# A change to a kernel

A Trainium2 kernel in Tile. Each change is traced through the code before it is run; then its result is given, and at the end why.

## The inputs

From the reference program:

~~~python
kernel_name = 'mk_conv_preact_d2_conv_nchw768_ffd36f'
def setup_inputs(seed: int = 0):
    np.random.seed(seed)
    _w = jnp.asarray
    def _rec_inputs():
        import jax
        import jax.numpy as jnp
        _gk = jax.random.key(seed)
        x = -0.0001538 + 1 * jax.random.normal(jax.random.fold_in(_gk, 1), (8, 768, 32, 32), jnp.float32)
        return x
    x = _rec_inputs()
    def _L0_conv_setup():
        import jax, jax.numpy as jnp
        import numpy as np
        NUM_HEADS = 12
        key = jax.random.key(seed)
        k1, k2, k3 = jax.random.split(key, 3)
        B, C, H, W = (8, 768, 32, 32)
        x = jax.random.normal(k1, (B, C, H, W), dtype=jnp.float32)
        W_qkv = jax.random.normal(k2, (3 * C, C), dtype=jnp.float32) * C ** (-0.5)
        W_proj = jax.random.normal(k3, (C, C), dtype=jnp.float32) * C ** (-0.5)
        b_proj = jnp.zeros((C,), dtype=jnp.float32)
        return {'x': x, 'W_qkv': W_qkv, 'W_proj': W_proj, 'b_proj': b_proj}
    _L0_conv_all = _L0_conv_setup()
    _L0_conv_in = {k: v for k, v in _L0_conv_all.items() if k in ('W_qkv', 'W_proj', 'b_proj', )}
    del _L0_conv_all
    def _L1_conv_setup():
        import jax, jax.numpy as jnp
        import numpy as np
        K = 7
        PAD = K // 2
        EPS = 1e-12
        def _offsets():
            offs = []
            offs += [(i, i) for i in range(K)]
            offs += [(i, K // 2) for i in range(K)]
            offs += [(i, K - 1 - i) for i in range(K)]
            offs += [(K // 2, i) for i in range(K)]
            return offs
        key = jax.random.key(seed)
        k1, k2, k3 = jax.random.split(key, 3)
        B, C, H, W = (8, 768, 64, 64)
        OUT_C = 768
        feature = jax.random.normal(k1, (B, C, H, W), dtype=jnp.float32)
        conv_w = jax.random.normal(k2, (OUT_C, C + 4 * K), dtype=jnp.float32) * 0.02
        conv_b = jax.random.normal(k3, (OUT_C,), dtype=jnp.float32) * 0.02
        return {'feature': feature, 'conv_w': conv_w, 'conv_b': conv_b}
    _L1_conv_all = _L1_conv_setup()
    _L1_conv_in = {k: v for k, v in _L1_conv_all.items() if k in ('conv_w', 'conv_b', )}
    del _L1_conv_all
    return {
        "x": x,
        "L0_conv_W_qkv": _L0_conv_in["W_qkv"],
        "L0_conv_W_proj": _L0_conv_in["W_proj"],
        "L0_conv_b_proj": _L0_conv_in["b_proj"],
        "L1_conv_conv_w": _L1_conv_in["conv_w"],
        "L1_conv_conv_b": _L1_conv_in["conv_b"],
    }
~~~

## The kernel

This version passes the check below. Parts that the changes do not touch are left out, as marked.

~~~python
import concourse.bass as bass
import concourse.tile as tile
from concourse import bass_isa, mybir
from concourse._compat import with_exitstack
from concourse.masks import make_identity
F32 = mybir.dt.float32
AF = mybir.ActivationFunctionType
ALU = mybir.AluOpType
AX = mybir.AxisListType
PSUM = bass.MemoryType.PSUM
DRAM = bass.MemoryType.DRAM
P = 128
NB, C, H, W = 8, 768, 32, 32
N = H * W
J = C // P
NH, HD = 12, 64
HP = NH // 2
MT = N // P
HF = N // 2
GN_EPS = 1e-5
NORM_EPS2 = 1e-24
STEP = (33, 32, 31, 1)
RUNS = ((0, 0, 4), (31, -1, 3), (62, -2, 5), (93, -3, 7))
AHEAD_OF = [o for first, _, count in RUNS for o in range(first, first + count)][1:]
NA = len(AHEAD_OF)
PAD = 99
WIN = P + PAD
ROW = PAD + N + PAD
NCORR = 28
NCH = 2 * NA + 4
NROW = NA + 2
HH = NH // 2
JH = J // 2
KW = HH * HD
STEPS = 4
AHEAD, LAG = 3, 4
SUMMED = ((0, 2, 4, 5), (3, 4, 5))
KVBLOCKS = 5
TBLOCKS = 7
TAIL = 14.0
EXP, SUM, STEP_US = 1.08, 1.28, 1.92
KV_US, T_US, CORR_US = 1.95, 2.58, 0.86
BANK = {1: "x", 6: "x", 7: "x", 4: "x", 5: "y", 3: "y", 2: "z"}
FIRST, LAST = (1, 5, 2), (4, 3, 2)
PAIR = ((0, 1), (1, 1), (0, 5), (1, 5), (0, 6), (1, 6), (0, 3), (0, 7), (1, 7), (1, 3), (0, 4), (1, 4), (0, 2), (1, 2))
SINGLE = ((2, 1), (2, 5), (2, 2), (2, 6), (2, 3), (2, 7), (2, 4))
ORDER = (1, 5, 6, 3, 7, 4, 2)
def windows(ap, *dims):
    return bass.AP(tensor=ap.tensor, offset=ap.offset, ap=[list(d) for d in dims])
class Clock:
    def __init__(self):
        self.now, self.count, self.jobs = 0.0, 0, []
        self.act, self.rows, self.poll = 0.0, ([], []), lambda: None
        self.dve = 0.0
    def after(self, us, job):
        self.count += 1
        self.jobs.append((self.now + us, self.count, job))
    def after_dve(self, us, job):
        self.after(max(self.dve - self.now, 0.0) + us, job)
    def act_work(self, us, may, job, row=0):
        self.rows[row].append((us, may, job))
    def feed_act(self):
        while self.act <= self.now + 1.0:
            self.poll()
            firsts = [(row, row[0][1]()) for row in self.rows if row]
            can = [(max(at - self.act, 0.0) > 0.3, n) for n, (_, at) in enumerate(firsts) if at is not None]
            if not can:
                return
            row, at = firsts[min(can)[1]]
            us, _, job = row.pop(0)
            self.act = max(self.act, at, self.now - 2.0) + us
            job()
    def pass_time(self, us):
        until = self.now + us
        while True:
            self.feed_act()
            due = min(self.jobs, key=lambda j: j[:2], default=None)
            if due is None or due[0] > until:
                break
            self.jobs.remove(due)
            self.now = max(self.now, due[0])
            due[2]()
        self.now = until
        self.feed_act()
    def wait(self, *keys, ready):
        while not ready.issuperset(keys):
            self.pass_time(0.5)
    def settle(self):
        while self.jobs:
            self.pass_time(1.0)
class Vector:
    FIXED = {"tensor_tensor_reduce": 0.25, "bn_aggr": 0.4}
    PER_ELEMENT = {"reciprocal": 0.0062, "tensor_scalar": 0.0007, "memset": 0.0005}
    def __init__(self, engine, clock):
        self.engine, self.clock = engine, clock
    def __getattr__(self, name):
        def timed(*args, **kw):
            count = 1
            for ap in (kw.get("out", args[0] if args else None), kw.get("in_")):
                if ap is not None:
                    free = 1
                    for n in ap.shape[1:]:
                        free *= n
                    count = max(count, free)
            us = self.FIXED.get(name, 0.15) + self.PER_ELEMENT.get(name, 0.00104) * count
            self.clock.dve = max(self.clock.dve, self.clock.now) + us
            return getattr(self.engine, name)(*args, **kw)
        return timed
@with_exitstack
def two_layers(ctx, tc, x, wkv, wproj, bproj, wconv, wcorr, bconv, out):
    nc = tc.nc
    def pool(name, bufs, **kw):
        return ctx.enter_context(tc.tile_pool(name=name, bufs=bufs, **kw))
# ... lines 114 to 117 left out
    rdpool = pool("rdpool", 1)
# ... lines 119 to 121 left out
    wtpool = pool("wtpool", TBLOCKS)
# ... lines 123 to 137 left out
    clock = Clock()
    later = clock
    vector = Vector(nc.vector, clock)
    ready = set()
    def work(shape, name):
        return wk.tile(shape, F32, tag="wk", name=name)
    def other(shape, name):
        return smp.tile(shape, F32, tag="sm", name=name)
    def small(name):
        return other([P, 512], name)
    xv = x.rearrange("b (p j) n -> b p j n", j=J)
    ov = out.rearrange("b (p j) n -> b p j n", j=J)
    def image_tile(pl, tag, name):
        return pl.tile([P, J, N], F32, tag=tag, name=name)
    def load(t, src, *queues):
        for j in range(J):
            (queues or (nc.sync,))[j % max(len(queues), 1)].dma_start(out=t[:, j, :], in_=src[:, j, :])
        return t
    def act_copy(us, to, at):
        nc.scalar.copy(to, at)
        clock.act = max(clock.act, clock.now) + us
    def kv_block(half, row, col):
        at = col * C + half * KW
        return wkv[:, row * JH : (row + 1) * JH, at : at + KW]
    def t_block(kind, row, col):
        w, ins = (wproj, range(col, HP, 2)) if kind == "p" else (wconv, range(col * JH, (col + 1) * JH))
        return [w[:, k, row * JH : (row + 1) * JH, :] for k in ins]
    kv_sums = {(h, p): dconst.tile([P, JH, KW], F32, name=f"kvs{h}_{p}") for h in range(2) for p in (4, 5, 6, 7)}
    t_sums = {(k, p): dconst.tile([JH, P, JH, P], F32, name=f"ts{k}_{p}") for k in "pc" for p in ORDER}
    class WeightSums:
        def __init__(self, which, *queues):
            self.which = which
            flat = image_tile(fpool, "f", f"ws{which}").rearrange("p j n -> p (j n)")
            self.at = [flat[:, n * JH * KW : (n + 1) * JH * KW] for n in range(5)]
            for n in range(4):
                r, c = divmod(n, 2)
                queue = queues[n % len(queues)]
                if which in (0, 1):
                    queue.dma_start(out=self.at[n].rearrange("p (k m) -> p k m", k=JH), in_=kv_block(which, r, c))
                else:
                    for k, src in enumerate(t_block(which, r, c)):
                        to = self.at[n].rearrange("p (k i m) -> p k i m", k=JH, i=JH)
                        queue.dma_start(out=to[:, k, :, :], in_=src)
# ... lines 181 to 195 left out
        def step(self, engine, p, to, a, b, op, queue):
            engine.tensor_tensor(to, a, b, op)
            self.store(p, to, queue)
        def store(self, p, at, queue):
            if self.which in (0, 1):
                queue.dma_start(out=kv_sums[self.which, p], in_=at.rearrange("p (k m) -> p k m", k=JH))
            else:
                v = at.rearrange("p (k i m) -> p k i m", k=JH, i=JH)
                for i in range(JH):
                    queue.dma_start(out=t_sums[self.which, p][i], in_=v[:, :, i, :])
    class KvStream:
        def __init__(self):
            self.keys = [(b, h, d, p) for b in range(NB) for h in range(2) for d in range(2) for p in ORDER]
            self.loaded, self.tiles, self.gone = 0, {}, set()
        def fill(self):
            while self.loaded < len(self.keys):
                if self.loaded >= KVBLOCKS and self.keys[self.loaded - KVBLOCKS] not in self.gone:
                    return
                b, h, d, p = key = self.keys[self.loaded]
                t = kvpool.tile([P, JH, KW], F32, tag="kv", name=f"kv{b}_{h}_{d}_{p}")
                direct = {1: (0, 0), 3: (1, 1), 2: (1, 0)}
                nc.sync.dma_start(out=t, in_=kv_block(h, *direct[p]) if p in direct else kv_sums[h, p])
                self.tiles[key] = t
                self.loaded += 1
        def done(self, key):
            self.gone.add(key)
            del self.tiles[key]
            self.fill()
    class TStream:
        def __init__(self):
            self.keys = []
            for b in range(NB + 1):
                for kind in ["c"] * (b > 0) + ["p"] * (b < NB):
                    self.keys += [(kind, g, p) for g, p in PAIR + SINGLE]
            self.loaded, self.tiles = 0, []
        def fill(self):
            if self.loaded < len(self.keys):
                kind, g, p = self.keys[self.loaded]
                t = wtpool.tile([P, JH, P], F32, tag="wt", name=f"wt{self.loaded}")
                nc.sync.dma_start(out=t, in_=t_sums[kind, p][g])
                self.tiles.append(t)
                self.loaded += 1
        def take(self, kind, g, p):
            at = self.loaded - len(self.tiles)
            assert self.keys[at] == (kind, g, p)
            return self.tiles.pop(0)
    class Banks:
        def __init__(self):
            self.count, self.due, self.open, self.free = {"x": 0, "y": 0}, {}, {}, {}
        def finish(self, slot):
            job = self.due.pop(slot, None)
            if job:
                self.free[slot] = job()
        def product(self, g, p, us, width, pairs, taken):
            bank = BANK[p]
            of = "x" if bank == "x" else "y"
            if p in FIRST:
# ... lines 253 to 256 left out
                t = (xbank if of == "x" else ybank).tile([P, width], F32, tag=of, name=f"{bank}{self.count[of]}")
# ... lines 258 to 269 left out
    ident = const.tile([P, P], F32, name="ident")
    make_identity(nc, ident)
    group = const.tile([P, P // 4, 4], F32, name="group")
# ... lines 273 to 279 left out
    mask = const.tile([P, NA + 1], F32, name="mask")
    nc.gpsimd.memset(mask, 1.0)
    for q in range(0, P, W):
        at = 0
        for _, right, count in RUNS:
# ... lines 285 to 291 left out
    ones = const.tile([P, HD], F32, name="ones")
    nc.gpsimd.memset(ones, 1.0)
    neghalf = const.tile([P, 4], F32, name="neghalf")
    nc.gpsimd.memset(neghalf, -0.5)
    wcorr_sb = const.tile([P, J, P], F32, name="wcorr_sb")
    nc.gpsimd.memset(wcorr_sb, 0.0)
    cs = const.tile([P, 3, HF], F32, name="cs")
    nc.gpsimd.memset(cs, 0.0)
    bproj_sb = const.tile([P, J], F32, name="bproj_sb")
    bconv_sb = const.tile([P, J], F32, name="bconv_sb")
    nc.sync.dma_start(out=bproj_sb, in_=bproj)
    nc.sync.dma_start(out=bconv_sb, in_=bconv)
    rows = [dconst.tile([NROW, ROW], F32, name=f"rows{i}") for i in range(2)]
    windowed = [dconst.tile([MT, P, WIN], F32, name=f"windowed{i}") for i in range(2)]
    def load_corr_weights():
        zero = cs[0:NROW, 0, 0:PAD]
        for r in rows:
            nc.sync.dma_start(out=r[:, 0:PAD], in_=zero)
            nc.sync.dma_start(out=r[:, PAD + N : ROW], in_=zero)
        for line, step in enumerate(STEP):
            for j in (1, 2, 3):
                n, k = AHEAD_OF.index(step * j), 3 * line + j - 1
                nc.sync.dma_start(out=wcorr_sb[n : n + 1, :, :], in_=wcorr[k : k + 1, :, :])
                nc.sync.dma_start(out=wcorr_sb[NA + n : NA + n + 1, :, :], in_=wcorr[12 + k : 13 + k, :, :])
        nc.sync.dma_start(out=wcorr_sb[2 * NA : NCH, :, :], in_=wcorr[24:28, :, :])
    later.after(45.0, load_corr_weights)
    def gn_tile(name):
        return st.tile([P, 2 * J, 6], F32, tag="bn", bufs=2, name=name)
    def gn_stats(bn, t, j, hf):
        vector.bn_stats(out=bn[:, 2 * j + hf, :], in_=t[:, j, hf * HF : (hf + 1) * HF])
    class Norm:
        def __init__(self, bn, name):
            self.name = name
            self.mv = st.tile([P, 2], F32, tag="mv", bufs=2, name=f"mv{name}")
            vector.bn_aggr(out=self.mv, in_=bn)
        def means(self):
            name, mv = self.name, self.mv
            pm = small(f"pm{name}")
            nc.tensor.matmul(pm[:, 0:1], lhsT=group_m, rhs=mv[:, 0:1], start=True, stop=True)
            self.mean = st.tile([P, 1], F32, tag="mean", bufs=2, name=f"mean{name}")
            vector.tensor_copy(self.mean, pm[:, 0:1])
            d = st.tile([P, 1], F32, tag="d", name=f"d{name}")
            vector.tensor_tensor(d, mv[:, 0:1], self.mean, ALU.subtract)
            self.e = st.tile([P, 1], F32, tag="e", bufs=2, name=f"e{name}")
            vector.scalar_tensor_tensor(self.e, d, d, mv[:, 1:2], ALU.mult, ALU.add)
        def spreads(self):
            name = self.name
            pv = small(f"pv{name}")
            nc.tensor.matmul(pv[:, 0:1], lhsT=group_m, rhs=self.e, start=True, stop=True)
            ve = st.tile([P, 1], F32, tag="ve", name=f"ve{name}")
            vector.tensor_scalar(ve, pv[:, 0:1], GN_EPS, None, ALU.add)
            self.rstd = st.tile([P, 1], F32, tag="rstd", bufs=2, name=f"rstd{name}")
            nc.gpsimd.tensor_tensor(self.rstd, ve, neghalf[:, 0:1], ALU.pow)
        def apply(self, to, src, key, apart):
            def chunk(j):
                vector.tensor_scalar(to[:, j, :], src[:, j, :], self.mean, self.rstd, ALU.subtract, ALU.mult)
                if j + 1 < J:
                    later.after(apart, lambda: chunk(j + 1))
                else:
                    ready.add(key)
            chunk(0)
    def first_norm(b, xn, apart):
        bn = gn_tile(f"bn1_{b}")
        def stats(j):
            for hf in range(2):
                gn_stats(bn, xn, j, hf)
            if j + 1 < J:
                later.after(2 * apart, lambda: stats(j + 1))
            else:
                norm = Norm(bn, f"a{b}")
                later.after_dve(0.3, norm.means)
                later.after_dve(3.0, norm.spreads)
                later.after_dve(5.0, lambda: norm.apply(xn, xn, ("xn", b), apart))
        stats(0)
    def head_m2(bn, m2, name):
        d = st.tile([P, MT * HH], F32, tag="hd", name=f"hd{name}")
        s = st.tile([P, MT * HH], F32, tag="hs", name=f"hs{name}")
        by_tile = [a.rearrange("p (t h) -> p t h", h=HH) for a in (d, s)]
        vector.tensor_tensor(d, bn[:, :, 1], bn[:, :, 4], ALU.subtract)
        vector.tensor_tensor(s, bn[:, :, 2], bn[:, :, 5], ALU.add)
        vector.tensor_tensor(d, d, d, ALU.mult)
        vector.scalar_tensor_tensor(
            m2.rearrange("p h t -> p t h"), by_tile[0], float(HD // 4), by_tile[1], ALU.mult, ALU.add
        )
    def to_rows(cols, dr, name):
        pt = small(f"pt{name}")
        nc.tensor.transpose(pt[0 : MT * HH, 0:P], cols.rearrange("p h t -> p (h t)"), ident)
        rs = work([MT * HH, P], f"rs{name}")
        vector.tensor_copy(rs, pt[0 : MT * HH, 0:P])
        nc.sync.dma_start(out=dr.rearrange("h (t p) -> (h t) p", p=P), in_=rs)
    class KeysValues:
        def __init__(self, b, xn):
            self.b, self.xn = b, xn
            self.vt = [vopool.tile([P, MT, 2, HD], F32, tag="vo", name=f"v{b}_{hp}") for hp in range(HP)]
            self.nk, self.kdr, self.m2, self.vdr = [], [], [], []
            self.sums, self.part, self.bn = {}, {}, {}
        def units(self, half):
            out = []
            for d in range(2):
                for n, (q, p) in enumerate(PAIR):
                    out.append((KV_US, (), lambda d=d, n=n, q=q, p=p: self.unit(half, d, n, 2 * d + q, p)))
            return out
        def block(self, g, row, col):
            t = 2 * g + row
            return self.xn[:, col * JH : (col + 1) * JH, t * P : (t + 1) * P]
        def make_sums(self, half, gs):
            for g in gs:
                self.sums[g] = sumpool.tile([P, 4, JH, P], F32, tag="s", name=f"s{self.b}_{half}_{g}")
            a = {g: [self.block(g, r, c) for r in range(2) for c in range(2)] for g in gs}
            for g in gs:
                nc.gpsimd.tensor_tensor(self.sums[g][:, 0], a[g][2], a[g][3], ALU.add)
            for g in gs:
                nc.gpsimd.tensor_tensor(self.sums[g][:, 1], self.sums[g][:, 0], a[g][0], ALU.subtract)
            for g in gs:
                nc.gpsimd.tensor_tensor(self.sums[g][:, 3], a[g][1], self.sums[g][:, 1], ALU.subtract)
            for g in gs:
                nc.gpsimd.tensor_tensor(self.sums[g][:, 2], a[g][0], a[g][2], ALU.subtract)
        def unit(self, half, d, n, g, p):
            b = self.b
            if n == 0:
                self.make_sums(half, (2 * d, 2 * d + 1))
            s = self.sums[g]
            a = {1: self.block(g, 0, 0), 2: self.block(g, 0, 1), 4: self.block(g, 1, 1)}
            a.update({5: s[:, 0], 6: s[:, 1], 7: s[:, 2], 3: s[:, 3]})
            w = kv_stream.tiles[b, half, d, p]
            pairs = [(a[p][:, k, :], w[:, k, :]) for k in range(JH)]
            banks.product(g, p, KV_US, KW, pairs, lambda ps: self.take(half, g, p, ps))
            if p not in [q for _, q in PAIR[n + 1 :]]:
                kv_stream.done((b, half, d, p))
            if d == 1 and n == len(PAIR) - 1:
                later.after(KV_US + 0.5, lambda: later.after_dve(0.0, lambda: self.spread(half)))
        def stats(self, kind, half, t, src):
            if (kind, half) not in self.bn:
                self.bn[kind, half] = st.tile([P, MT * HH, 6], F32, tag=f"{kind}bn", name=f"{kind}bn{self.b}_{half}")
            for h in range(HH):
                vector.bn_stats(out=self.bn[kind, half][:, t * HH + h, :], in_=src(h))
        def take(self, half, g, p, ps):
            t = 2 * g + (p in (5, 7, 4))
            def copy(to, at):
                if half == 0:
                    act_copy(0.48 if p == 1 else 0.28, to, at)
                else:
                    vector.tensor_copy(to, at)
            if p == 1:
                self.part[g] = st.tile([P, KW], F32, tag="kpart", bufs=2, name=f"kp{self.b}_{half}_{g}")
                copy(self.part[g], ps)
            elif p == 2:
                part = self.part[g]
                vector.tensor_tensor(part, ps, part, ALU.add)
                self.stats("k", half, t, lambda h: part[:, h * HD : (h + 1) * HD])
            elif p == 4:
                self.stats("k", half, t, lambda h: ps[:, h * HD : (h + 1) * HD])
            else:
# ... lines 445 to 454 left out
        def spread(self, half):
            b = self.b
            name = f"{b}_{half}"
            km2 = st.tile([P, HH, MT], F32, tag="km2", bufs=2, name=f"km2{name}")
            head_m2(self.bn["k", half], km2, f"k{name}")
            top = st.tile([P, HH], F32, tag="top", name=f"top{name}")
            vector.tensor_reduce(top, km2, AX.X, ALU.max)
            most = st.tile([P, HH], F32, tag="most", name=f"most{name}")
            nc.gpsimd.partition_all_reduce(most, top, P, bass_isa.ReduceOp.max)
            m2 = st.tile([P, HH, MT], F32, tag="vm2", bufs=4, name=f"vm2{name}")
            head_m2(self.bn["v", half], m2, f"v{name}")
            nk = st.tile([P, HH, MT], F32, tag="nk", bufs=4, name=f"nk{name}")
            kdr, vdr = [dpool.tile([HH, N], F32, tag=f"{kind}dr", name=f"{kind}dr{name}") for kind in "kv"]
            for of, new in ((self.m2, m2), (self.nk, nk), (self.kdr, kdr), (self.vdr, vdr)):
                of.append(new)
            def values():
                to_rows(m2, vdr, f"v{name}")
                ready.add(("v", b, half))
            def keys():
                for h in range(HH):
                    vector.tensor_scalar(
                        nk[:, h, :], km2[:, h, :], most[:, h : h + 1], HD ** -0.5 / (HD - 1) ** 2,
                        ALU.subtract, ALU.mult,
                    )
                ready.add(("nk", b, half))
                if not set(SUMMED[b > 0]).issuperset(range(3 * half, 3 * half + 3)):
                    later.after_dve(0.5, rows)
            def rows():
                to_rows(nk, kdr, f"k{name}")
                ready.add(("k", b, half))
            later.after_dve(0.3, values)
            later.after_dve(1.5, keys)
    class Pair:
        def __init__(self, b, hp, kv, ot):
            half = hp // 3
            self.b, self.hp, self.half, self.vt, self.ot, self.kv = b, hp, half, kv.vt[hp], ot, kv
            self.summed = hp in SUMMED[b > 0]
            self.rows_at = {}
            self.over, self.spread_at, self.bk_free, self.out_at = False, None, False, None
            self.exs, self.bc, self.bk = {}, [], []
            self.passes = {"e": 0, "s": 0}
        def heads(self):
            return [(e, 2 * self.hp + e - HH * self.half) for e in range(2)]
        def rows(self, kind, e):
            pl, of = (bcpool, self.kv.vdr) if kind == "c" else (bkpool, self.kv.kdr)
            h = self.heads()[e][1]
            bc = pl.tile([P, N], F32, tag=f"b{kind}", name=f"b{kind}{self.b}_{self.hp}_{e}")
            nc.sync.dma_start(out=bc, in_=windows(of[self.half][h : h + 1, :], (0, P), (1, N)))
            (self.bc if kind == "c" else self.bk).append(bc)
            self.rows_at[kind, e] = clock.now + 6.0
        def exponentials(self, t):
            self.exs[t] = []
            for e, h in self.heads():
                ex = expool.tile([P, N], F32, tag="ex", name=f"ex{self.b}_{self.hp}_{e}_{t}")
                nc.scalar.activation(ex, self.bc[e], AF.Exp, scale=self.kv.nk[self.half][:, h, t : t + 1])
                self.exs[t].append(ex)
            self.passes["e"] += 1
        def denominators(self, t, e):
            if t == 0 and e == 0:
                self.sums = st.tile([P, 2, MT], F32, tag="sums", bufs=2, name=f"sums{self.b}_{self.hp}")
            h = self.heads()[e][1]
            junk = junkpool.tile([P, N], mybir.dt.bfloat16, tag="junk", name=f"junk{self.b}_{self.hp}_{e}_{t}")
# ... lines 517 to 524 left out
        def products(self, t):
            if t == 0:
                self.av = avp.tile([P, 2, HF], F32, tag="av", name=f"av{self.b}_{self.hp}")
# ... lines 528 to 534 left out
            if t == MT - 1:
                later.after(STEP_US + 0.2, self.evacuate)
            if self.summed:
                if t == 0:
                    self.acc = [bkpool.tile([P, N], F32, tag="bk", name=f"acc{self.b}_{self.hp}_{e}") for e in range(2)]
                for acc, ex in zip(self.acc, exs):
                    if t == 0:
                        vector.tensor_copy(acc, ex)
                    else:
                        vector.tensor_tensor(acc, acc, ex, ALU.add)
                if t == MT - 1:
                    later.after_dve(0.5, self.sum_up if self.hp < HP - 1 else self.sum_up_last)
            elif t == MT - 1:
                self.over = True
                self.try_finish()
        def evacuate(self):
            for hf in range(2):
                act_copy(0.55, self.ot[:, hf * HF : (hf + 1) * HF], self.av[:, hf, :])
            self.out_at = clock.act
        def sum_up(self):
            b, hp = self.b, self.hp
            den = other([P, HF], f"den{b}_{hp}")
            for e in range(2):
                for hf in range(2):
                    at = 2 * e + hf
                    nc.tensor.matmul(
                        den[at * 32 : (at + 1) * 32, :], lhsT=ones[:, 0:32], rhs=self.acc[e][:, hf * HF : (hf + 1) * HF],
                        start=True, stop=True,
                    )
            self.bk_free = True
            inv = st.tile([P, 2 * MT], F32, tag="inv", bufs=2, name=f"inv{b}_{hp}")
            dr = [dpool.tile([2, N], F32, tag=f"den{n}", name=f"den{n}_{b}_{hp}") for n in range(2)]
            def out():
                ds = denpool.tile([P, HF], F32, tag="den", name=f"ds{b}_{hp}")
                act_copy(0.55, ds, den)
                for at in range(4):
                    nc.sync.dma_start(
                        out=dr[0][at // 2 : at // 2 + 1, at % 2 * HF : (at % 2 + 1) * HF], in_=ds[32 * at : 32 * at + 1, :]
                    )
                later.after(6.0, spread)
            def spread():
                nc.sync.dma_start(out=inv, in_=dr[0].rearrange("e (p n) -> (e p) n", n=2 * MT))
                later.after(4.0, invert)
            def invert():
                vector.reciprocal(inv, inv)
                later.after_dve(0.2, to_rows)
            def to_rows():
                nc.sync.dma_start(out=dr[1].rearrange("e (p n) -> (e p) n", n=2 * MT), in_=inv)
                later.after(4.0, load)
            def load():
                self.load_inverses([dr[1][e : e + 1, :] for e in range(2)])
                later.after(6.0, self.finish)
            later.after(1.3, out)
        def load_inverses(self, rows):
            self.rd = rdpool.tile([P, N], F32, tag="rd", name=f"rd{self.b}_{self.hp}")
            for e in range(2):
                nc.sync.dma_start(out=self.rd[e * HD : (e + 1) * HD, :], in_=windows(rows[e], (0, HD), (1, N)))
        def sum_up_last(self):
            dens = []
            for hf in range(2):
                at = slice(hf * HF, (hf + 1) * HF)
                den = other([P, HF], f"den{self.b}_{self.hp}_{hf}")
                for e in range(2):
                    nc.tensor.matmul(
                        den[e * HD : (e + 1) * HD, :], lhsT=ones, rhs=self.acc[e][:, at], start=True, stop=True
                    )
                dens.append(den)
            self.rd = self.acc[0]
            for hf, den in enumerate(dens):
                vector.reciprocal(self.rd[:, hf * HF : (hf + 1) * HF], den)
            later.after_dve(0.0, self.finish)
        def invert(self):
            self.inv = st.tile([P, 2 * MT], F32, tag="inv", bufs=2, name=f"inv{self.b}_{self.hp}")
            vector.reciprocal(self.inv, self.sums.rearrange("p e t -> p (e t)"))
            later.after_dve(0.5, self.spread)
        def spread(self):
            b, hp = self.b, self.hp
            self.spread_at = clock.now
            self.try_finish()
            pt = small(f"it{b}_{hp}")
            nc.tensor.transpose(pt[0 : 2 * MT, 0:P], self.inv, ident)
            row = work([2 * MT, P], f"ir{b}_{hp}")
            vector.tensor_copy(row, pt[0 : 2 * MT, 0:P])
            dr = dpool.tile([2 * MT, P], F32, tag="inv", name=f"di{b}_{hp}")
            nc.sync.dma_start(out=dr, in_=row)
            later.after(4.0, lambda: self.load_inverses([dr[e * MT : e * MT + 1, :] for e in range(2)]))
        def try_finish(self):
            if self.over and self.spread_at is not None:
                later.after(max(STEP_US + 3.0, self.spread_at + 10.0 - clock.now), self.finish)
        def finish(self):
            vector.tensor_tensor(self.ot, self.ot, self.rd, ALU.mult)
            self.bk_free = True
            ready.add(("ot", self.b, self.hp))
    class Attention:
        def __init__(self, b, kv, ots):
            self.b = b
            self.pairs = [Pair(b, hp, kv, ots[hp]) for hp in range(HP)]
            self.made = self.done = self.summed = 0
            clock.poll = self.load_rows
            for pair in self.pairs:
                for t in range(MT):
                    self.exp_work(pair, t)
                for e in range(2):
                    for t in range(MT):
                        self.sum_work(pair, t, e)
        def sum_work(self, pair, t, e):
            if pair.summed:
                clock.act_work(0.0, lambda: 0.0, self.skip, 1)
            else:
                clock.act_work(
                    SUM, lambda: pair.rows_at.get(("k", e)), lambda: self.denominators(pair, t, e), 1
                )
        def skip(self):
            self.summed += 0.5
        def denominators(self, pair, t, e):
            pair.denominators(t, e)
            self.summed += 0.5
        def exp_work(self, pair, t):
            def may():
                if ("c", 1) not in pair.rows_at or self.made - self.done >= AHEAD or self.made - self.summed > LAG:
                    return None
                return max(pair.rows_at["c", 1], clock.now if self.made - self.done == AHEAD - 1 else 0.0)
            def job():
                pair.exponentials(t)
                self.made += 1
                self.exp_at = clock.act
            clock.act_work(2 * EXP, may, job)
        def load_rows(self):
            for hp, pair in enumerate(self.pairs):
                if not ready.issuperset((("v", self.b, pair.half), ("nk", self.b, pair.half))):
                    return
                before = self.pairs[hp - 1] if hp else None
                for e in range(2):
                    if ("c", e) not in pair.rows_at and (hp < 2 or self.pairs[hp - 2].passes["e"] == MT):
                        pair.rows("c", e)
                    if pair.summed or ("k", e) in pair.rows_at or ("k", self.b, pair.half) not in ready:
                        continue
                    if not hp or (before.bk_free if before.summed else before.passes["s"] >= MT * (e + 1)):
                        pair.rows("k", e)
        def over(self):
            return self.done == HP * MT
        def can_run(self):
            hp, t = divmod(self.done, MT)
            if t == 0 and hp:
                before = self.pairs[hp - 1]
                if before.out_at is None or clock.now < before.out_at:
                    return False
                if self.pairs[hp].summed and not before.bk_free:
                    return False
            return self.made >= self.done + AHEAD and self.exp_at <= clock.now + 1.0
        def run(self):
            hp, t0 = divmod(self.done, MT)
            for t in range(t0, t0 + STEPS):
                while t not in self.pairs[hp].exs:
                    clock.pass_time(0.25)
                self.pairs[hp].products(t)
                self.done += 1
                clock.pass_time(STEP_US)
    class Wide:
        def __init__(self, kind, name, acc, bias, operand, finished, more=None):
            self.kind, self.name, self.acc, self.bias = kind, name, acc, bias
            self.operand, self.finished, self.more = operand, finished, more
        def unit(self, g, p):
            w = t_stream.take(self.kind, g, p)
            pairs = [(w[:, k, :], self.operand(p, k)) for k in range(JH)]
            us = T_US
            if self.more and p in (2, 3, 7, 4):
                pairs.append(self.more(g + JH * (p in (7, 4)), p))
                us += CORR_US
            banks.product(g, p, us, HF, pairs, lambda ps: self.take(g, p, ps))
            t_stream.fill()
        def take(self, g, p, ps):
            i = g + (JH if p in (5, 7, 4) else 0)
            hf = 1 if p in (5, 6, 3, 7) else 0
            to = self.acc[:, i, hf * HF : (hf + 1) * HF]
            if p in (1, 5, 6, 4):
                vector.scalar_tensor_tensor(to, ps, self.bias[:, i : i + 1], to, ALU.add, ALU.add)
            else:
                vector.tensor_tensor(to, ps, to, ALU.add)
            if p in (2, 7, 3, 4):
                self.finished(i, hf)
            return clock.dve
        def units(self):
            return [(T_US, (), lambda g=g, p=p: self.unit(g, p)) for g, p in PAIR + SINGLE]
    class TokenSums:
        def __init__(self, name, low, high, third=None):
            self.low, self.high = low, high
            self.name = name
            self.third = third or [a[:, HF:] for a in low]
        def place(self, n):
            return sumpool.tile([P, JH, HF], F32, tag="s", name=f"t{n}{self.name}")
        def first(self):
            self.t1 = self.place(1)
            for k in range(JH):
                a = self.low[k]
                vector.tensor_tensor(self.t1[:, k, :], a[:, HF:], a[:, :HF], ALU.subtract)
        def second(self):
            self.t2 = self.place(2)
            for k in range(JH):
                vector.tensor_tensor(self.t2[:, k, :], self.high[k][:, HF:], self.t1[:, k, :], ALU.subtract)
        def thirds(self):
            for k in range(JH):
                vector.tensor_tensor(self.third[k], self.high[k][:, HF:], self.low[k][:, HF:], ALU.subtract)
        def fourth(self):
            self.t4 = self.place(4)
            for k in range(JH):
                vector.tensor_tensor(self.t4[:, k, :], self.high[k][:, :HF], self.t2[:, k, :], ALU.subtract)
        def operand(self, p, k):
            if p in (5, 6, 4):
                return getattr(self, {5: "t1", 6: "t2", 4: "t4"}[p])[:, k, :]
            return {
                1: self.low[k][:, :HF], 7: self.third[k], 3: self.high[k][:, HF:], 2: self.high[k][:, :HF]
            }[p]
    class Corr:
        def __init__(self, b, f):
            self.b, self.f = b, f
        def gram(self, t):
# ... lines 752 to 759 left out
            def out():
                win = winpool.tile([P, WIN], F32, tag="win", name=f"win{b}_{t}")
                if n < WIN:
                    vector.memset(win[:, n:WIN], 0.0)
                act_copy(0.4, win[:, :n], ps[:, :n])
                nc.sync.dma_start(out=windowed[b % 2][t], in_=win)
                if t % 4 == 3:
                    later.after(4.0, lambda: self.diagonals(t // 4))
            later.after(2.6, out)
        def diagonals(self, hf):
            b = self.b
            dd = st.tile([P, 4, NA + 1], F32, tag="dd", bufs=2, name=f"dd{b}_{hf}")
            at = 0
            for first, _, count in RUNS:
                nc.sync.dma_start(
                    out=dd[:, :, at : at + count],
                    in_=windows(windowed[b % 2][4 * hf, 0:1, first:], (WIN + 1, P), (P * WIN, 4), (1, count)),
                )
                at += count
            later.after(6.0, lambda: self.scale(hf, dd))
        def scale(self, hf, dd):
            b = self.b
            m = st.tile([P, 4], F32, tag="m", name=f"m{b}_{hf}")
            vector.tensor_scalar(m, dd[:, :, 0], NORM_EPS2, None, ALU.max)
            rn = st.tile([P, 4], F32, tag="rn", name=f"rn{b}_{hf}")
            nc.gpsimd.tensor_tensor(rn, m, neghalf, ALU.pow)
            def columns():
                dn = st.tile([P, 4, NROW], F32, tag="dn", name=f"dn{b}_{hf}")
                vector.tensor_copy(dn[:, :, 0], rn)
                for q in range(4):
                    vector.scalar_tensor_tensor(dn[:, q, 1:NROW], dd[:, q, :], rn[:, q : q + 1], mask, ALU.mult, ALU.mult)
                later.after_dve(0.7, lambda: to_dram(dn))
            def to_dram(dn):
                pt = small(f"ct{b}_{hf}")
                nc.tensor.transpose(pt[0 : 4 * NROW, 0:P], dn.rearrange("p q r -> p (q r)"), ident)
                cr = work([4 * NROW, P], f"cr{b}_{hf}")
                vector.tensor_copy(cr, pt[0 : 4 * NROW, 0:P])
                for q in range(4):
                    at = PAD + hf * HF + q * P
                    nc.sync.dma_start(out=rows[b % 2][:, at : at + P], in_=cr[q * NROW : (q + 1) * NROW, :])
                if hf == 1:
                    later.after(3.0, self.gather)
            later.after_dve(1.5, columns)
        def gather(self):
            b, r = self.b, rows[self.b % 2]
            u = cs.rearrange("p a n -> p (a n)")[0:NCH, 0:N]
            v = uvpool.tile([NCH, N], F32, tag="uv", name=f"v{b}")
# ... lines 807 to 819 left out
            def product():
                vector.tensor_tensor(u, u, v, ALU.mult)
                vector.tensor_tensor(cs[0:NCH, 2, :], cs[0:NCH, 0, :], cs[0:NCH, 1, :], ALU.subtract)
                later.after_dve(0.2, lambda: ready.add(("cs", b)))
            later.after(8.0, product)
    class Conv:
        def __init__(self, b, f, acc, after):
            self.b, self.f, self.acc, self.after = b, f, acc, after
            self.joined = b < NB - 1
            self.parts = {(i, hf, part) for i in range(J) for hf in range(2) for part in ("f" if self.joined else "fc")}
            self.sums = TokenSums(f"f{b}", [f[:, k, :] for k in range(JH)], [f[:, JH + k, :] for k in range(JH)])
        def start(self):
            if self.acc is None:
                self.acc = load(image_tile(xnpool, "xn", f"x1_{self.b}"), x1_dram[self.b])
            if self.b == NB - 1:
                self.sums.third = [expool.tile([P, N], F32, tag="ex", name=f"t3_{k}")[:, :HF] for k in range(JH)]
# ... lines 836 to 845 left out
        def thirds(self):
            self.sums.thirds()
            ready.add(("third", self.b))
            later.after_dve(3.0, self.fourth)
        def fourth(self):
            self.sums.fourth()
            ready.add(("fourth", self.b))
        def units(self):
            b = self.b
            need = {7: (("third", b),), 4: (("fourth", b),)}
            out = []
            for g, p in PAIR + SINGLE:
                keys, us = need.get(p, ()), T_US
                if self.joined and p in (2, 3, 7, 4):
                    keys, us = keys + (("cs", b),), us + CORR_US
                out.append((us, keys, lambda g=g, p=p: self.wide.unit(g, p)))
            return out
        def corr_units(self):
            b = self.b
            return [(0.9, (("cs", b),), lambda i=i, hf=hf: self.corr(i, hf)) for hf in range(2) for i in range(J)]
        def corr(self, i, hf):
            ps = other([P, HF], f"cc{self.b}_{i}_{hf}")
            nc.tensor.matmul(ps, lhsT=wcorr_sb[:, i, :], rhs=cs[:, hf, :], start=True, stop=True)
            to = self.acc[:, i, hf * HF : (hf + 1) * HF]
            def taken():
                vector.tensor_tensor(to, ps, to, ALU.add)
                self.done(i, hf, "c")
            later.after(1.0, taken)
        def done(self, i, hf, part):
            self.parts.remove((i, hf, part))
            if not any(q[:2] == (i, hf) for q in self.parts):
                at = slice(hf * HF, (hf + 1) * HF)
                nc.sync.dma_start(out=ov[self.b, :, i, at], in_=self.acc[:, i, at])
            if not self.parts:
                later.after(6.0, self.after)
    x1_dram = {}
    def work_off(rest, attention=None):
        while rest or (attention and not attention.over()):
            if attention and not attention.over():
                clock.feed_act()
                if attention.can_run():
                    attention.run()
                    continue
                if ("v", attention.b, 1) in ready and sum(r[0] for r in rest) <= TAIL:
                    clock.pass_time(0.5)
                    continue
            if rest and ready.issuperset(rest[0][1]):
                us, _, unit = rest.pop(0)
                unit()
                clock.pass_time(us)
            else:
                clock.pass_time(0.5)
    def project(b, ots):
        f = load(image_tile(fpool, "f", f"f{b}"), xv[b])
        bn = gn_tile(f"bn2_{b}")
        if b + 1 < NB:
            x1_dram[b] = dpool.tile([P, J, N], F32, tag="x1", name=f"x1d{b}")
        left = {(i, hf) for i in range(J) for hf in range(2)}
        def finished(i, hf):
            gn_stats(bn, f, i, hf)
            left.remove((i, hf))
            if b + 1 < NB and (i, 1 - hf) not in left:
                nc.sync.dma_start(out=x1_dram[b][:, i, :], in_=f[:, i, :])
            if not left:
                later.after(0.1, normalise)
        def normalise():
            norm = Norm(bn, f"b{b}")
            later.after_dve(0.3, norm.means)
            later.after_dve(3.0, norm.spreads)
            def apply():
                to = f if b + 1 < NB else image_tile(xnpool, "xn", "f_last")
                layer1.append((to, f))
                norm.apply(to, f, ("f", b), 2.0 if b + 1 < NB else 0.0)
            later.after_dve(5.0, apply)
        sums = TokenSums(f"o{b}", ots[0::2], ots[1::2])
        clock.wait(("ot", b, HP - 2), ready=ready)
        sums.first()
        wide = Wide("p", f"p{b}", f, bproj_sb, sums.operand, finished)
        for n, (us, _, unit) in enumerate(wide.units()):
            if n == 4:
                clock.wait(("ot", b, HP - 1), ready=ready)
                sums.second()
                sums.thirds()
                sums.fourth()
            unit()
            clock.pass_time(us)
    def next_image(b):
        t = load(image_tile(xnpool, "xn", f"xn{b}"), xv[b])
        images.append(t)
        clock.after(12.0, lambda: first_norm(b, t, 1.2))
# ... lines 936 to 938 left out
    kv_stream.fill()
    clock.wait(("xn", 0), ready=ready)
    for n, (which, us) in enumerate(((1, 4.0), ("p", 60.0), ("c", 100.0))):
        def start(which=which):
            for k, step in enumerate(WeightSums(which, nc.sync).steps(nc.gpsimd, nc.sync)):
                later.after(8.0 + 5.0 * k, step)
# ... lines 945 to 948 left out
    kv = KeysValues(0, xn)
    work_off(kv.units(0))
    for b in range(NB + 1):
        rest, attention, ots = [], None, None
        if b < NB:
            ots = [v.rearrange("p t r d -> p (t r d)") for v in kv.vt]
            rest += kv.units(1)
            attention = Attention(b, kv, ots)
        if b:
            clock.wait(("f", b - 1), ready=ready)
            f, acc = layer1[b - 1]
            corr = Corr(b - 1, f)
            conv = Conv(
                b - 1, f, None if b < NB else acc, (lambda b=b: next_image(b + 1)) if b + 1 < NB else lambda: None
            )
            grams = [(2.5, (), lambda t=t: corr.gram(t)) for t in range(MT)]
            first, start = (0.0, (), conv.sums.first), (0.0, (), conv.start)
            if b < NB:
                for n, gram in enumerate(grams):
                    rest.insert(3 * (n + 1) + n, gram)
                rest.insert(len(rest) - 4, first)
                rest += [start] + conv.units()
            else:
                mixed = conv.units()
                for n, gram in enumerate(grams):
                    mixed.insert(2 * (n + 1) + n - 1, gram)
                rest += [first, start] + mixed + conv.corr_units()
        elif NB > 1:
            rest.append((0.0, (), lambda: later.after(30.0, lambda: next_image(1))))
        work_off(rest, attention)
        if b < NB:
            project(b, ots)
            if b + 1 < NB:
                clock.wait(("xn", b + 1), ready=ready)
                kv = KeysValues(b + 1, images[b + 1])
                work_off(kv.units(0))
            else:
                clock.wait(("f", b), ready=ready)
    clock.settle()
def kernel(**inputs):
# ... lines 989 to 1008 left out
    args = [
        nc.dram_tensor(k, v.shape, mybir.dt.from_np(v.dtype), kind="ExternalInput").ap() for k, v in arrays.items()
    ]
    args.append(nc.dram_tensor("out_0_dram", (NB, C, N), F32, kind="ExternalOutput").ap())
# ... lines 1013 to 1017 left out
~~~

## The check

Each version is built for the chip and then run in the instruction-level simulator with its race detector on. The run must end, and the outputs must be finite and agree with the reference within bounds. A version can fail by a data race, a semaphore race, a deadlock, NaN or inf, wrong values, a read of memory that it has not written, or a refusal by the build. The simulator fills memory that was never written with NaN and refuses most reads of bytes that still belong to an earlier tile. Tile gives a tile its slot at its first write; tiles of one tag take their slots in the order in which the code first writes them, while other ready work may be reordered; a deadlock over slots is found when the kernel is built.

## Change 1, to the kernel above

~~~diff
--- before.py
+++ after.py
@@ -34,9 +34,10 @@
 KW = HH * HD
 STEPS = 4
 AHEAD, LAG = 3, 4
-SUMMED = ((0, 2, 4, 5), (3, 4, 5))
+SUMMED = ((2, 3, 4, 5), (3, 4, 5))
 KVBLOCKS = 5
 TBLOCKS = 7
+HELD = 12
 TAIL = 14.0
 EXP, SUM, STEP_US = 1.08, 1.28, 1.92
 KV_US, T_US, CORR_US = 1.95, 2.58, 0.86
@@ -384,7 +385,7 @@
             self.b, self.xn = b, xn
             self.vt = [vopool.tile([P, MT, 2, HD], F32, tag="vo", name=f"v{b}_{hp}") for hp in range(HP)]
             self.nk, self.kdr, self.m2, self.vdr = [], [], [], []
-            self.sums, self.part, self.bn = {}, {}, {}
+            self.sums, self.part, self.bn, self.over = {}, {}, {}, False
         def units(self, half):
             out = []
             for d in range(2):
@@ -419,6 +420,7 @@
             if p not in [q for _, q in PAIR[n + 1 :]]:
                 kv_stream.done((b, half, d, p))
             if d == 1 and n == len(PAIR) - 1:
+                self.over = half == 1
                 later.after(KV_US + 0.5, lambda: later.after_dve(0.0, lambda: self.spread(half)))
         def stats(self, kind, half, t, src):
             if (kind, half) not in self.bn:
@@ -599,7 +601,8 @@
                         den[e * HD : (e + 1) * HD, :], lhsT=ones, rhs=self.acc[e][:, at], start=True, stop=True
                     )
                 dens.append(den)
-            self.rd = self.acc[0]
+            self.bk_free = True
+            self.rd = rdpool.tile([P, N], F32, tag="rd", name=f"rd{self.b}_{self.hp}")
             for hf, den in enumerate(dens):
                 vector.reciprocal(self.rd[:, hf * HF : (hf + 1) * HF], den)
             later.after_dve(0.0, self.finish)
@@ -627,7 +630,7 @@
             ready.add(("ot", self.b, self.hp))
     class Attention:
         def __init__(self, b, kv, ots):
-            self.b = b
+            self.b, self.kv = b, kv
             self.pairs = [Pair(b, hp, kv, ots[hp]) for hp in range(HP)]
             self.made = self.done = self.summed = 0
             clock.poll = self.load_rows
@@ -681,6 +684,8 @@
                     return False
                 if self.pairs[hp].summed and not before.bk_free:
                     return False
+            if self.b == 0 and self.done >= HELD and ("v", 0, 1) not in ready and not self.kv.over:
+                return False
             return self.made >= self.done + AHEAD and self.exp_at <= clock.now + 1.0
         def run(self):
             hp, t0 = divmod(self.done, MT)
@@ -971,10 +976,10 @@
             else:
                 mixed = conv.units()
                 for n, gram in enumerate(grams):
-                    mixed.insert(2 * (n + 1) + n - 1, gram)
+                    mixed.insert(2 * n + 2, gram)
                 rest += [first, start] + mixed + conv.corr_units()
         elif NB > 1:
-            rest.append((0.0, (), lambda: later.after(30.0, lambda: next_image(1))))
+            rest.append((0.0, (), lambda: next_image(1)))
         work_off(rest, attention)
         if b < NB:
             project(b, ots)
~~~

### Trace

1. Hunks in order.
- `SUMMED[0]` goes from `(0, 2, 4, 5)` to `(2, 3, 4, 5)`. It decides which image-0 pairs use tag "bk" as `acc` and which load key rows. `HELD = 12` is new.
- `KeysValues.over` is set to False in `__init__`, then to `half == 1` at the last unit of a half.
- `sum_up_last` sets `bk_free` and takes `rd` from `rdpool` (one buffer, tag "rd") in place of `acc[0]`.
- `Attention` keeps `self.kv`, and `can_run` gains a hold for image 0.
- The last image's gram insert index goes from `3n+1` to `2n+2`.
- `next_image(1)` is called directly, not 30 µs later.

2. SUMMED, key rows. Pairs 0 and 1 of image 0 now need `("k", 0, 0)`. `keys` runs `rows` when the set is not a superset of the half. For half 0, {2,3,4,5} misses 0 and 1, so `to_rows(nk, kdr, ...)` runs. For half 1, {3,4,5} is contained, so `kdr` of half 1 is never written. Does anything read it? `load_rows` has `if pair.summed or ("k", e) in pair.rows_at ...: continue`, and pairs 3, 4 and 5 are all summed, so `rows("k", e)` is never called for that half. Images above 0 already have this shape through `(3, 4, 5)`. The unwritten tile takes no slot.

3. SUMMED, slots of "bk". Pair 0 loads two row tiles (`not hp`). Pair 1 loads row e once `before.passes["s"] >= MT * (e + 1)`, that is 8 and then 16. Pair 2 writes `acc` at `products(0)`, and `can_run` demands `before.bk_free`, which for unsummed pair 1 is set at its last `denominators` call. Pair 3 then waits for pair 2's `sum_up`, which sets the flag after its four matmuls. So every reader of the old "bk" tiles is in the program before the new first write, whatever the number of buffers.

4. Python progress under the new set. Row 1 of the clock holds 16 jobs per pair. For pairs 0 and 1 they wait on `rows_at[("k", e)]`, then add 0.5 each. `exp_work` stops when `made - summed > 4`. With made 5 and summed 0 it stops until key rows arrive, and rows depend only on `("k", 0, 0)` and pair 0's passes. For pairs 2 to 5 `skip` costs nothing and lifts `summed` to 48. Could pair 1's sums starve? Their `may` does not look at `made`, so they go on. The `denominators` body is partly left out; unsummed pairs 0 and 1 already go through it in every later image. Progress holds.

5. The hold. `done` grows by 4: 0, 4, 8, 12. At 12 (pair 1, t=4) `can_run` returns False while `("v", 0, 1)` is not ready and `kv.over` is False. In `work_off` the shortcut with `TAIL` needs that same "v" key, so it is skipped, and `rest[0]` is a half-1 unit with empty keys, always ready. Twenty-eight units are popped; d=1, n=13 sets `self.over = half == 1`, i.e. True. The hold ends without needing the "v" key. First trip: `done` 0, no hold. Last trip: `over` True, no hold. During it `made` stops at 15 and pair 1's `av` accumulation stays open across units writing other PSUM tiles, as already happens between blocks of four steps.

6. Name check. `KeysValues.over` is a plain bool and that class has no method of the name. `Attention.over()` is another class, and `self.kv.over` reads the first one. `__init__` writes it before any read.

7. `rd` in `sum_up_last`. Is it written before it is read? Two reciprocals cover columns 0:512 and 512:1024 on 128 partitions, because the `den` matmuls fill rows e*64 to e*64+63 for e=0 and 1. `finish` reads afterwards. PSUM input and SBUF output are legal for VectorE.

8. The one-slot question: can `rd` of pair 5 and `rd` of pair 4 lock each other? Let pair 4's last product be at T. Two adds put about 2.4 µs on DVE, so `sum_up` comes near T+2.9, `load` near T+18.5 plus DVE backlog, and `finish` 6 µs later, near T+24.5. Pair 5 starts near T+3.5, its last product is near T+17, and `sum_up_last` comes near T+20. So the reciprocals into pair 5's `rd` may be written in the code before pair 4's `finish`, which reads the slot they need. That is the tight place.

9. Follow it. The first reciprocal needs the slot; its release needs pair 4's multiply. The multiply needs `ot` of pair 4 (evacuated by ACT long before) and pair 4's `rd` DMA, itself needing `dr[1]`, `inv` and `dr[0]`, all written earlier. None needs pair 5's `rd`. The multiply is ready work that may move ahead of the blocked reciprocal on VectorE. No cycle.

10. What else is held meanwhile? The two `den` tiles hold "sm" PSUM slots until the reciprocals run. Later "sm" users, such as `norm.means` of image 1, wait, but pair 4's path after `out` uses no "sm" tile: a DMA, a reciprocal on `inv`, DMAs, a multiply. If backlog puts pair 5's reciprocal before pair 4's `load`, then pair 4's `rd` waits for pair 5's `finish`. That one needs `ot` of pair 5, evacuated at 2.1 µs after its last product, and its own `rd`. Again there is no path back.

11. `bk_free` of pair 5 has no reader: `can_run` and `load_rows` look only at the pair before within an image, and pair 0 skips the test. `acc` now ends its life at the matmuls, so a later "bk" tile only gets room sooner.

12. Gram positions, last image: indices 2, 4, ..., 16 in a list growing from 21 to 29, each in range. One unit (2.58 µs) stands between grams instead of two. All eight still come before `conv.corr_units()`, whose key `("cs", 7)` is added by `gather`'s product after gram 7. Diagonals of the two halves read disjoint `windowed[1][0:4]` and `[4:8]`; four grams and units take about 20 µs, so half 0's chain of about 12 µs is emitted before half 1's. Units of p 7 and 4 wait on keys that clock jobs set, not grams. The `gram` body is partly left out; its PSUM tile is not visible, but eight calls remain eight calls.

13. `next_image(1)`. It stands behind all half-1 units in `rest`, so every matmul and GpSimd read of `xn0` is already in the program when `xn1` is loaded, even with a single "xn" buffer. If "v" becomes ready first, the `TAIL` branch holds it until attention is over; then `rest` still pops it, before `project(0)`. Thus `("xn", 1)` is always set later. Its "bn", "mv", "mean" and "rstd" tiles have two buffers each, and the second norm of image 0 is emitted after its 21 projection units.

14. Weight sums are timed by the clock (starts at 4, 60 and 100 µs). Does the earlier work make the stream read `t_sums` before they are stored? Half-1 units (55 µs) plus 48 attention steps (92 µs) still lie before `project(0)`, on top of half 0's 55 µs; the hold only reorders these. `steps` is left out, so its length is not known, but the total before `project(0)` is not materially shorter.

15. Weighing. No certain fault was met. The riskiest new access is the reciprocal into the single "rd" slot while pair 4's multiply may still be outstanding; it is closed by `vector.tensor_tensor(self.ot, self.ot, self.rd, ALU.mult)`, whose inputs never depend on pair 5's `rd`. Remaining doubt is a slot deadlock there. The forecast is that the version passes.

Verdict before the run: it passes the check (chance of passing: 82 in 100).

### Result

The version deadlocked.

~~~text
DeadlockException: Deadlock detected!
Tile rd0_5_1761 (needed by I-1762, InstReciprocal from kernel.py::108) is waiting for a slot of tag 'rd' of pool 'rdpool' (bufs=1); all of that tag's slots are held by rd0_4_1752.
Tile wt7_1773 (needed by I-1774, InstDMACopy from kernel.py::236) is waiting for a slot of tag 'wt' of pool 'wtpool' (bufs=7); all of that tag's slots are held by wt0_1299, wt1_1301, wt2_1303, wt3_1305, wt4_1307, wt5_1309, wt6_1311.
If the tiles on a line above must be live at the same time, raise bufs= for their tag or give some of them another tag.
  line 1018, in kernel: with tile.TileContext(nc) as tc:
~~~

## Trying a fix

Line one: the reciprocal I-1762 needs the only "rd" slot for rd0_5, while rd0_4 holds it. The changed line `self.rd = rdpool.tile(...)` in `sum_up_last` set this off; `acc[0]` needed no new slot. Pair 4's `finish` reads rd0_4 only 6 µs after `load`. As step 8 counts, pair 5's reciprocals can come before it in the code; step 9 relied on the multiply overtaking them on VectorE, which the run did not bear out. Line two follows: wt7 waits for wt0 to wt6, whose matmuls need the token sums and `ot` of pair 4. A repair can put pair 4's multiply first in the code. Waiting for ("ot", b, HP - 2) does so without another 4 KiB buffer and keeps the change.

~~~diff
--- before.py
+++ after.py
@@ -593,4 +593,7 @@
                 nc.sync.dma_start(out=self.rd[e * HD : (e + 1) * HD, :], in_=windows(rows[e], (0, HD), (1, N)))
         def sum_up_last(self):
+            if ("ot", self.b, HP - 2) not in ready:
+                later.after(0.5, self.sum_up_last)
+                return
             dens = []
             for hf in range(2):
~~~

Both reciprocals now follow the last reader of pair 4's `rd`, so the single slot is released by earlier code. Pair 4's chain needs nothing from pair 5, and `project` waits for the same key before its own wait for pair 5, so the retries end. No tile is added. The `den` matmuls may now fall among projection units and use "sm" slots there. Doubt remains about that order and about the other timing changes, which the deadlock may have hidden. Chance of passing: 80 in 100.

The patched version passed the check.

The run confirms that with pair 4's `finish` before `sum_up_last` the build gets through and the rest of the change holds; the patched version was not run on a chip. The patch cures the fault for the check. It gives up an overlap: the `den` matmuls wait too, though only the reciprocals take the slot. `load_inverses`, which also first-writes "rd", still takes its place after the previous pair's `finish` from clock times alone; a gate there would make that order explicit. One detail of the text before the patch is too wide: of the units that hold wt0 to wt6, the last, (0, 3), reads only `ot` of pairs 1, 3 and 5, and the other six read `ot` of pair 4 or a token sum.

## Why change 1 failed

The rule that decides the case is Tile's: a slot of a tag returns only after every accessor of its old tile, and "rd" has one slot. Under `tc.manual_schedule()`, which this kernel enters for all engines, a later reader does not overtake a blocked writer on the same engine. Before the change, `self.rd = self.acc[0]` kept pair 5 off this tag.

On a chip. The build stops while the instructions are being ordered, so no program exists and nothing reaches a chip.

The trace in hindsight. Step 8 found the place and the right order. Step 9 closed it wrongly: "The multiply is ready work that may move ahead of the blocked reciprocal on VectorE". That some ready work may be reordered was taken as a promise about this instruction. A one-buffer tag with its new first write coded ahead of the old tile's reader, both on VectorE, should have been held as a likely cycle.

Step 10 asked what else was held but missed that "wt" tiles wait on projection units reading `ots[4]`. Its other case, with pair 5's reciprocal written before pair 4's `load`, closes with "Again there is no path back" on the same promise; if pair 4's `finish` were then written before pair 5's, its multiply would stand on VectorE ahead of the one that frees the slot. The patched version excludes that case as well, since pair 4's `finish` comes after its `load`.

Step 15 named the right access but cited the multiply's independence of pair 5's `rd`, which settles data dependence and not order on the engine. The step 8 times of `sum_up` and `sum_up_last` leave out DVE backlog: the two adds of a step take about 2.43 µs against a step of 1.92, so both can come a few µs later than stated. Step 3 goes too far with "whatever the number of buffers": pair 0's second row tile is loaded before the readers of its first are written, so the argument needs at least two "bk" buffers. This has no part in the deadlock.

To carry over. When a tile moves onto a one-buffer tag, check whether every access of the previous tile is written before the new tile's first write. Where one comes later, show that neither it nor anything it waits for, by data, slot or order on the engine, is that blocked write or stands behind it on an engine, and do not rely on reordering to show it.
